# A change to a kernel

A Trainium2 kernel in Tile for eight cores. Each change is traced through the code before it is run; then its result is given, and at the end why.

## The inputs

From the reference program:

~~~python
kernel_name = 'mk_macaron_d2_jaxref_r8_d865b0'
~~~

The reference program's inputs, by name, type and shape, before any split over the cores:

~~~text
L0_attn_x: bfloat16 [8, 256, 128]
L0_attn_Wq: bfloat16 [128, 128]
L0_attn_Wk: bfloat16 [128, 128]
L0_attn_Wv: bfloat16 [128, 128]
L0_attn_Wo: bfloat16 [128, 128]
L0_attn_Wbeta: bfloat16 [16, 128]
L0_attn_rms_weight: bfloat16 [128]
L0_ffn_gate_w: bfloat16 [8, 128]
L0_ffn_gate_b: bfloat16 [8]
L0_ffn_w1: bfloat16 [8, 128, 512]
L0_ffn_b1: bfloat16 [8, 512]
L0_ffn_w2: bfloat16 [8, 512, 128]
L0_ffn_b2: bfloat16 [8, 128]
L1_attn_w_qkv: bfloat16 [128, 384]
L1_attn_w_out: bfloat16 [128, 128]
L1_attn_b_out: bfloat16 [128]
L1_attn_gamma: bfloat16 [128]
L1_attn_beta: bfloat16 [128]
L1_ffn_Wg: bfloat16 [128, 8]
L1_ffn_W1: bfloat16 [8, 128, 256]
L1_ffn_W2: bfloat16 [8, 256, 128]
~~~

## The kernel

This version passes the check below. Parts that the changes do not touch are left out, as marked.

~~~python
import ml_dtypes
import numpy as np
from concourse import bass, mybir
F32 = mybir.dt.float32
BF = mybir.dt.bfloat16
A = mybir.AluOpType
AF = mybir.ActivationFunctionType
AX = mybir.AxisListType
NC8 = [list(range(8))]
def input_shard_spec():
    return {"L0_attn_x": (("core_a", "core_b", "hbm"), None, None)}
def kernel(tc, ins, outs):
    nc = tc.nc
    V, S, G, PE = nc.vector, nc.scalar, nc.gpsimd, nc.tensor
    cand = np.array([-1, -2, -3, -4, -6, -8, -11, -14, -18, -22, -27, -32, -38, -44, -50, -58], dtype=np.float64)
    t0 = np.tile((2.0 ** cand[::-1]), 8).astype(np.float32)
    tab = np.zeros((128, 20), np.float64)
    tab[:, 0] = t0
    edges = np.concatenate([[0.0], 2.0 ** cand[::-1], [1.0]])
    c1 = np.tile(np.arange(1, 17), 8)
    for r in range(1, 6):
        tab[:, 3 + r] = c1 * 16.0 ** -r
# ... lines 23 to 31 left out
    maskd_c = np.tile(np.kron(-np.eye(8), np.ones((8, 1))), (2, 1))
# ... lines 33 to 37 left out
    for nl in range(4):
# ... lines 39 to 42 left out
    with ExitStack() as st:
# ... lines 44 to 47 left out
        py = st.enter_context(tc.psum_pool(name="py", bufs=1))
        pm = st.enter_context(tc.psum_pool(name="pm", bufs=1))
        dp = st.enter_context(tc.tile_pool(name="dram", bufs=1, space=bass.MemoryType.DRAM))
        def ct(shape, dt, name):
            return cp.tile(shape, dt, name=name)
# ... lines 53 to 92 left out
        def bc(name, key):
            r = ct([128, 128], BF, name)
            nc.gpsimd.dma_start(out=r[:], in_=ins[key][:].partition_broadcast(128))
            return r
# ... lines 97 to 99 left out
        ident = ct([128, 128], BF, "ident")
        V.tensor_copy(ident[:], identf)
        blkb = ct([128, 128], BF, "blkb")
        trib = ct([128, 128], BF, "trib")
# ... lines 104 to 106 left out
        def mt(shape, dt=F32, tag="m"):
            cnt[0] += 1
            return pm.tile(shape, dt, name=f"pm{cnt[0]}", tag=tag)
        def at(shape, dt, tag):
            cnt[0] += 1
            return cur[0].tile(shape, dt, name=f"a_{tag}_{cnt[0]}", tag="a_" + tag)
        def hps(shape, dt):
            cnt[0] += 1
            return ph.tile(shape, dt, name=f"hx{cnt[0]}", tag="h")
        def pyt(i, shape, dt):
            cnt[0] += 1
            return py.tile(shape, dt, name=f"pyx{cnt[0]}", offset=2048 * i)
        def py2(shape, dt, tag):
            cnt[0] += 1
            k_ = py2i[0] % 2
            py2i[0] += 1
            return py.tile(shape, dt, name=f"pz{cnt[0]}", offset=4096 * k_)
        py2i = [0]
        cur = [None]
        def wt(shape, dt, tag):
            cnt[0] += 1
            return wp.tile(shape, dt, name=f"{tag}_{cnt[0]}", tag=tag)
# ... lines 129 to 133 left out
        p = mt([128, 32], BF)
        PE.transpose(p[:], b1r[:], ident[:32, :32])
        V.tensor_copy(b1T[:], p[:])
        x = ct([128, 2, 128], F32, "x")
# ... lines 138 to 141 left out
        V.memset(eps6[:], 1e-6 * 2.0 ** -40)
        def rsqrt(dst, src, eps):
            if eps is None:
                S.activation(out=dst, in_=src, func=AF.Ln)
            else:
                S.activation(out=dst, in_=src, func=AF.Ln, bias=eps5[:, 0:1])
            S.activation(out=dst, in_=dst, func=AF.Exp, scale=-0.5)
        def stats(src):
            mv, rs = [], []
            for T in range(2):
                stt = wt([128, 6], F32, f"bnst{T}")
                m_ = wt([128, 2], F32, f"bnmv{T}")
                V.bn_stats(out=stt[:], in_=src[:, T, :])
                V.bn_aggr(out=m_[:], in_=stt[:])
                mv.append(m_)
# ... lines 157 to 164 left out
        V.memset(wz[:], 1.0)
        def warm_pe(n):
            if n:
                p = mt([128, 512], F32)
                for _ in range(n):
                    PE.matmul(p[:], lhsT=wz[:, 0:128], rhs=wz[:], start=True, stop=True)
        def ln_T(src, want_f32=True, warm=0):
            xn = wt([128, 2, 128], F32, "xn")
            mv, rs = stats(src)
            warm_pe(warm)
            ps = []
            for T in range(2):
                V.tensor_scalar(out=xn[:, T, :], in0=src[:, T, :], scalar1=mv[T][:, 0:1], scalar2=rs[T][:, 0:1],
                                op0=A.subtract, op1=A.mult)
                p = hps([128, 128], F32)
                PE.transpose(p[:], xn[:, T, :], identf)
                ps.append(p)
            xT = wt([128, 256], BF, "xT")
            if not want_f32:
                V.tensor_copy(xT[:, 0:128], ps[0][:])
                S.copy(xT[:, 128:256], ps[1][:])
                return xn, xT, None
            xTf = wt([128, 256], F32, "xTf")
            V.tensor_copy(xTf[:, 0:128], ps[0][:])
            S.copy(xTf[:, 128:256], ps[1][:])
            V.tensor_copy(xT[:, 128:256], ps[1][:])
            S.copy(xT[:, 0:128], ps[0][:])
            return xn, xT, xTf
        def logits(xTf, gT):
            lp = mt([128, 2, 8], F32)
            for T in range(2):
                PE.matmul(lp[:, T, :], lhsT=xTf[:, T * 128:(T + 1) * 128], rhs=gT[:], start=True, stop=True)
            return lp
        def softmax(lg, extra=None):
# ... lines 199 to 212 left out
        def hid_mm(xT, Wa, e, c2, bank=None):
            cnt[0] += 1
            hp = hps([128, 2, 256], F32) if bank is None else pyt(bank, [128, 2, 256], F32)
            for i in range(2):
                c = c2 * 2 + i
                PE.matmul(hp[:, i, :], lhsT=Wa[:, e, c * 128:(c + 1) * 128], rhs=xT[:], start=True, stop=True)
            return hp
        def hid_act(hp, e, c2, bias, k):
            cnt[0] += 1
            hs = w2p.tile([128, 2, 256], BF, name=f"hs{cnt[0]}", tag="hs")
# ... lines 223 to 225 left out
            for i in range(2):
                c = e * 4 + c2 * 2 + i
                if k % 3 != 1:
                    S.activation(out=hs[:, i, :], in_=hp[:, i, :], func=AF.Relu, bias=bias[:, c:c + 1])
                else:
                    V.tensor_scalar(out=hs[:, i, :], in0=hp[:, i, :], scalar1=bias[:, c:c + 1], scalar2=0.0, op0=A.add, op1=A.max)
            return hs
        def ffn0(warm, hook=None):
# ... lines 234 to 242 left out
            def extra(s8):
                V.tensor_tensor(out=mk[:], in0=lg[:], in1=s8[:, :, 1:2].broadcast_to([128, 2, 8]), op=A.is_ge)
                hs[1] = hid_act(hp[1], 0, 1, b1T, 1)
# ... lines 246 to 250 left out
            for e in range(8):
                y = pyt(e % 2, [128, 2, 128], F32)
                for T in range(2):
                    for c in range(4):
# ... lines 255 to 269 left out
                if e == 5:
                    bp = mt([128, 2, 128], F32)
                    for T in range(2):
                        PE.matmul(bp[:, T, :], lhsT=gT[:, T * 128:(T + 1) * 128], rhs=b2[:], start=True, stop=True)
                    V.tensor_tensor(out=x[:], in0=x[:], in1=bp[:], op=A.add)
                if e == 5 and hook:
                    hook()
        def ffn1(dst):
# ... lines 278 to 287 left out
            mine = cur[0].tile([128, 256], F32, name=f"mine{cnt[0]}", tag=f"mine{cnt[0]}")
            every = cur[0].tile([128, 8, 256], F32, name=f"every{cnt[0]}", tag=f"every{cnt[0]}")
            for T in range(2):
                p = mt([128, 128], F32) if T else pyt(3, [128, 128], F32)
                PE.transpose(p[:], prep[:, T].rearrange("p a b -> p (a b)"), identf)
                V.tensor_copy(mine[:, T * 128:T * 128 + 128], p[:])
# ... lines 294 to 305 left out
            for e in range(8):
                if e % 2 == 0:
                    y = pyt(e // 2, [128, 2, 2, 128], F32)
                if e + 3 < 8:
                    hp[e + 3] = hid_mm(xT, W1, e + 3, 0)
# ... lines 311 to 317 left out
            NV = 1072
            NA = 2048 - NV
# ... lines 320 to 324 left out
            for rnd in range(6):
# ... lines 326 to 328 left out
                V.tensor_scalar(out=ge[:], in0=ev[:, :NV], scalar1=tD, scalar2=NA / 2.0 - 255.5,
                                op0=A.is_ge, op1=A.add, accum_out=cn[:])
                rr = wt([128, 1], BF if 0 < rnd < 5 else F32, f"rr{rnd}")
                if 0 < rnd < 5:
                    pd, pa = pyt(rnd % 2, [128, 1], F32), pyt(2 + rnd % 2, [128, 1], F32)
                    for t_ in (pd, pa):
                        PE.matmul(t_[:], lhsT=identf, rhs=B_[:, rnd:rnd + 1], start=True, stop=False, skip_group_check=True)
                        for q in range(1, rnd):
                            PE.matmul(t_[:], lhsT=bls[q - 1][:], rhs=rrs[q][:], start=False, stop=False, skip_group_check=True)
                V.scalar_tensor_tensor(out=rr[:], in0=ca[:], scalar=0.5, in1=cn[:], op0=A.mult, op1=A.is_le)
                rrs.append(rr)
                if rnd == 0:
                    rf = wt([128, 2], F32, "rf")
                    V.tensor_scalar(out=rf[:], in0=tabs[:, 2:4], scalar1=rr[:, 0:1], scalar2=None, op0=A.mult)
                    cpn = pyt(0, [128, 2], F32)
                    PE.matmul(cpn[:], lhsT=blks, rhs=rf[:], start=True, stop=True)
                    w_ = wt([128, 1], BF, "w_")
                    V.tensor_scalar(out=w_[:], in0=cpn[:, 1:2], scalar1=float(2.0 ** -58), scalar2=None, op0=A.add)
# ... lines 347 to 354 left out
                    B_ = wt([128, 5], F32, "B_")
# ... lines 356 to 362 left out
                elif rnd < 5:
                    for t_ in (pd, pa):
                        PE.matmul(t_[:], lhsT=bls[rnd - 1][:], rhs=rr[:], start=False, stop=True, skip_group_check=True)
                    tS = wt([128, 1], F32, f"tS{rnd % 2}")
                    S.copy(tS[:], pa[:])
                    tD, tA = pd[:, 0:1], tS[:, 0:1]
                else:
                    lo16 = wt([128, 1], F32, "lo16")
                    S.activation(out=lo16[:], in_=tA, func=AF.Identity, scale=1.0 / 16.0, bias=ds[:, 1:2])
# ... lines 372 to 375 left out
            tp = mt([128, 8], F32)
            PE.matmul(tp[:], lhsT=ones[:], rhs=lob[:], start=True, stop=True)
            f = wt([128, 2, 8], F32, "f")
            V.tensor_tensor(out=f[:], in0=pr[:], in1=tp[:].unsqueeze(1).broadcast_to([128, 2, 8]), op=A.is_ge)
# ... lines 380 to 386 left out
            for T in range(2):
                yo = mt([128, 128], F32) if T else hps([128, 128], F32)
                for e in range(8):
                    if e in (2, 5, 7):
                        S.activation(out=dg[:, T, e], in_=ident[:], func=AF.Copy, scale=g[:, T, e:e + 1])
                    else:
                        V.tensor_scalar(out=dg[:, T, e], in0=ident[:], scalar1=g[:, T, e:e + 1], scalar2=None, op0=A.mult)
                    PE.matmul(yo[:], lhsT=dg[:, T, e], rhs=ysb[:, e, T, :], start=(e == 0), stop=(e == 7))
                if T == 0:
# ... lines 396 to 398 left out
        def silu_from(ps, out):
            th = wt([128, 2, 128], F32, "th")
            S.activation(out=th[:], in_=ps, func=AF.Exp, scale=-1.0)
            V.tensor_scalar(out=th[:], in0=th[:], scalar1=1.0, scalar2=None, op0=A.add)
            V.reciprocal(th[:], th[:])
            V.tensor_tensor(out=out, in0=th[:], in1=ps, op=A.mult)
        def attn0():
            xn, xT, _ = ln_T(x, False)
            xTb = xT[:].rearrange("p (a j t) -> p t a j", a=2, t=4)
            zp = [pyt(hh, [128, 4, 128], F32) for hh in range(2)]
            for t in range(8):
                for g in range(4):
                    PE.matmul(zp[t // 4][32 * g:32 * g + 32, t % 4, 0:100], lhsT=xTb[:, t // 2, t % 2], rhs=Wcat[:, g, :],
                              start=True, stop=True, tile_position=(0, 32 * g))
            H = [slice(0, 4), slice(4, 8)]
            ek = at([128, 8, 36], F32, "ek")
# ... lines 415 to 454 left out
            for s_ in range(7):
                n_ = 7 - s_
                o_ = off[s_]
                V.tensor_copy(kgt[:, :, o_:o_ + n_], kb[:, :, s_ + 1:8])
                (S.copy if s_ < 5 else V.tensor_copy)(kgs[:, :, o_:o_ + n_], kb[:, :, s_:s_ + 1].broadcast_to([128, 32, n_]))
            K = at([128, 8, 4, 8], F32, "K")
            V.tensor_tensor(out=K[:], in0=kv4, in1=nr[:].unsqueeze(3).broadcast_to([128, 8, 4, 8]), op=A.mult)
            Vv = at([128, 8, 4, 8], F32, "Vv")
            for hh in range(2):
                V.tensor_tensor(out=Vv[:, H[hh]].rearrange("p t n h -> p t (n h)"), in0=sgv[:, H[hh]], in1=zp[hh][:, :, 68:100], op=A.mult)
                S.copy(zq[:, H[hh]], zp[hh][:, :, 36:68])
            BK = at([128, 8, 4, 8], F32, "BK")
            G.tensor_tensor(out=BK[:], in0=K[:], in1=sgk[:, :, 32:36].unsqueeze(3).broadcast_to([128, 8, 4, 8]), op=A.mult)
            R = at([128, 8, 4, 8], F32, "R")
            S.copy(R[:], Vv[:])
            z1 = at([128, 7, 4, 8], F32, "z1")
            z2 = at([128, 7, 4, 8], F32, "z2")
            for s_ in range(7):
                n_ = 7 - s_
                a_, b_ = z1[:, 0:n_], z2[:, 0:n_]
                G.tensor_tensor(out=a_, in0=K[:, s_ + 1:8], in1=R[:, s_:s_ + 1].broadcast_to([128, n_, 4, 8]), op=A.mult)
                G.tensor_tensor(out=a_[:, :, :, 0:4], in0=a_[:, :, :, 0:4], in1=a_[:, :, :, 4:8], op=A.add)
                G.tensor_tensor(out=a_[:, :, :, 0:2], in0=a_[:, :, :, 0:2], in1=a_[:, :, :, 2:4], op=A.add)
                G.tensor_tensor(out=a_[:, :, :, 0], in0=a_[:, :, :, 0], in1=a_[:, :, :, 1], op=A.add)
                G.tensor_tensor(out=b_, in0=BK[:, s_:s_ + 1].broadcast_to([128, n_, 4, 8]), in1=a_[:, :, :, 0:1].broadcast_to([128, n_, 4, 8]), op=A.mult)
                G.tensor_tensor(out=R[:, s_ + 1:8], in0=R[:, s_ + 1:8], in1=b_, op=A.subtract)
            pr_ = at([128, 32, 32], BF, "gpr")
            V.tensor_tensor(out=pr_[:], in0=kgt[:], in1=kgs[:], op=A.mult)
            Gt = at([128, 4, 28], F32, "Gt")
            V.tensor_reduce(out=Gt[:], in_=pr_[:].rearrange("p (h n) r -> p n r h", n=4)[:, :, 0:28, :], axis=AX.X, op=A.add)
            KT = [at([128, 8, 128], BF, f"KT{i}") for i in range(2)]
            for i, src in enumerate((kgt, kgs)):
                p = hps([128, 8, 128], BF)
                for h in range(8):
                    PE.transpose(p[:, h, :], src[:, 4 * h:4 * h + 4, :].rearrange("p n r -> p (n r)"), ident[:])
                S.copy(KT[i][:], p[:])
            Stf = at([128, 4, 32, 64], BF, "Csb")[:].rearrange("p g j c -> p (g j c)")[:, 0:24 * 128].rearrange("p (i x) -> p i x", x=128)
            def st_chunk(q):
                i0, i1 = 8 * q, min(8 * q + 8, 28)
                p = pyt(q, [128, 8, 128], BF)
                for i in range(i0, i1):
                    PE.transpose(p[:, i - i0, :], Sm[:, i].rearrange("p n c -> p (n c)"), ident[:])
                if q < 3:
                    S.copy(Stf[:, i0:i1], p[:])
                for nl in range(4):
                    o_ = 32 * nl
                    dst = St[o_:o_ + 32, o_ + i0:o_ + i1, :]
                    if q < 3:
                        nc.sync.dma_start(out=dst, in_=Stf[o_:o_ + 32, i0:i1, :])
                    else:
                        S.copy(dst, p[o_:o_ + 32, 0:i1 - i0])
            GtT = Gt[:].rearrange("p n r -> p r n")
            for s_ in range(1, 7):
# ... lines 508 to 510 left out
                for r in range(s_):
# ... lines 512 to 517 left out
                    if len(pend) > 1 or r == s_ - 1:
                        while len(pend) > (0 if r == s_ - 1 else 1):
                            w, tm = pend.pop(0)
                            V.tensor_tensor(out=rows[:, :, :, 0:w], in0=rows[:, :, :, 0:w], in1=tm[:, 0:n_, :, 0:w], op=A.subtract)
                if s_ in (1, 2, 4, 6):
                    st_chunk((1, 2, 4, 6).index(s_))
            BKr = at([128, 8, 4, 8, 8], BF, "BKr")
            def rep_bk(ts):
                for t in ts:
                    S.copy(BKr[:, t], BK[:, t].unsqueeze(3).broadcast_to([128, 4, 8, 8]))
            rep_bk(range(4))
            Qh = at([128, 8, 4, 8], BF, "Qh")
            kb4 = kb[:].rearrange("p (h n) t -> p h n t", n=4)
            for h in range(8):
                w = 8 - h
                qp = at([128, 8, 4, 8], BF, f"qp{h % 2}")
                V.tensor_tensor(out=qp[:, 0:w], in0=kb4[:, h].unsqueeze(1).broadcast_to([128, w, 4, 8]), in1=kb4[:, h:8], op=A.mult)
                with nc.allow_low_precision("block outer products feed a bf16 matmul"):
                    V.tensor_reduce(out=Qh[:, h, :, h:8], in_=qp[:, 0:w].rearrange("p d n t -> p n d t"), axis=AX.X, op=A.add)
            for h in range(1, 8):
                S.copy(Qh[:, h, :, 0:h], Qh[:, 0:h, :, h].rearrange("p h n -> p n h"))
            QT = at([32, 8, 128], BF, "QT")
            p = hps([32, 8, 128], BF)
            for h in range(8):
                PE.transpose(p[:, h, :], Qh[:, h].rearrange("p n d -> p (n d)"), ident[:])
            S.copy(QT[:], p[:])
            KK = at([128, 8, 8, 128], BF, "KK")
            for h in range(8):
                V.tensor_tensor(out=KK[:, h], in0=KT[0][:, h, :].unsqueeze(1).broadcast_to([128, 8, 128]), in1=KT[1][:], op=A.mult)
            Csb = at([128, 4, 32, 64], BF, "Csb")
            Cx = Csb[:].rearrange("p g j c -> p (g j) c")
            KKv = KK[:].rearrange("p h d x -> p (h d) x")
            def c_chunk(q):
                jc, gh = q // 2, q % 2
                cp = pyt(q % 4, [128, 2, 4, 64], F32)
                for gl in range(2):
                    for jl in range(4):
                        x_ = (2 * gh + gl) * 32 + jc * 4 + jl
                        PE.matmul(cp[:, gl, jl, :], lhsT=St[:, :, x_], rhs=KKv[:, :, x_], start=True, stop=True)
                (S.copy if q % 2 == 0 or q < 5 else V.tensor_copy)(Csb[:, 2 * gh:2 * gh + 2, jc * 4:jc * 4 + 4, :], cp[:])
            Qx = at([128, 4, 16, 32], BF, "Qx")
            QTv = QT[:].rearrange("p h (a b j) -> p b h a j", a=2, b=2)
            for nl in range(4):
                p = hps([128, 16, 32], F32)
                for b_ in range(2):
                    PE.matmul(p[64 * b_:64 * b_ + 64], lhsT=rq_t[:, nl, :], rhs=QTv[:, b_], start=True, stop=True, tile_position=(0, 64 * b_))
                S.copy(Qx[:, nl], p[:])
            rep_bk(range(4, 8))
            warm_pe(8)
            SQc = [at([128, 8, 4, 16, 4], BF, f"SQ{i}") for i in range(2)]
            def build_sq(jc, ds, eng=V):
                for d in ds:
                    o_ = SQc[jc % 2][:, d].rearrange("p n a j -> p (n a) j")
                    i_ = Qx[:].rearrange("p n a j -> p (n a) j")[:, :, jc * 4:jc * 4 + 4]
                    if eng is S:
                        S.activation(out=o_, in_=i_, func=AF.Copy, scale=maskd[:, d:d + 1])
                    else:
                        V.tensor_scalar(out=o_, in0=i_, scalar1=maskd[:, d:d + 1], scalar2=None, op0=A.mult)
            build_sq(0, range(8))
            for q in range(8):
                c_chunk(q)
            Rb = at([128, 8, 4, 8], BF, "Rb")
            S.copy(Rb[:], R[:])
            Pd = at([128, 8, 4, 8, 8], BF, "Pd")
            for th in range(2):
                V.tensor_tensor(out=Pd[:, 4 * th:4 * th + 4].rearrange("p t n h d -> p (t n) h d"),
                                in0=BKr[:, 4 * th:4 * th + 4].rearrange("p t n h d -> p (t n) h d"),
                                in1=Rb[:, 4 * th:4 * th + 4].rearrange("p t n d -> p (t n) d").unsqueeze(2).broadcast_to([128, 16, 8, 8]), op=A.mult)
            for q in range(8, 16):
                c_chunk(q)
            nrq = at([128, 8, 4], F32, "nrq")
            sgq = at([128, 8, 32], F32, "sgq")
            tq_ = at([128, 8, 4, 8], F32, "tqq")
            Qr = at([128, 8, 4, 8, 8], BF, "Qr")
            Kb = at([128, 8, 4, 8], BF, "Kb")
            tkv = at([128, 7, 4, 8, 10], BF, "tkv")
            G.tensor_copy(Kb[:], K[:])
            G.tensor_scalar(out=tkv[:, :, :, :, 8], in0=Vv[:, 0:7], scalar1=-1.0, scalar2=None, op0=A.mult)
            SEQ = {2: (0,), 6: (1,), 8: (2,), 14: (4,), 15: (5,), 18: (6,), 19: (7,)}
            for k in range(8):
                SEQ[22 + k] = (8 + k,)
            def q_act(j):
                for i in SEQ.get(j, ()):
                    q_op(i)
            def q_op(i):
                if i == 0:
                    S.activation(out=sgq[:], in_=zq[:], func=AF.Exp, scale=-1.0)
                    G.tensor_scalar(out=sgq[:], in0=sgq[:], scalar1=float(2.0 ** 100), scalar2=1.0, op0=A.min, op1=A.add)
                elif i == 1:
                    S.activation(out=sgq[:], in_=sgq[:], func=AF.Ln)
                elif i == 2:
                    S.activation(out=sgq[:], in_=sgq[:], func=AF.Exp, scale=-1.0)
                    G.tensor_tensor(out=zq[:], in0=zq[:], in1=sgq[:], op=A.mult)
                    q4 = zq[:].rearrange("p t (n h) -> p t n h", h=8)
                    G.tensor_tensor(out=tq_[:], in0=q4, in1=q4, op=A.mult)
                    G.tensor_tensor(out=tq_[:, :, :, 0:4], in0=tq_[:, :, :, 0:4], in1=tq_[:, :, :, 4:8], op=A.add)
                    G.tensor_tensor(out=tq_[:, :, :, 0:2], in0=tq_[:, :, :, 0:2], in1=tq_[:, :, :, 2:4], op=A.add)
                    G.tensor_tensor(out=nrq[:], in0=tq_[:, :, :, 0], in1=tq_[:, :, :, 1], op=A.add)
                    G.tensor_scalar(out=nrq[:], in0=nrq[:], scalar1=float(2.0 ** -60), scalar2=None, op0=A.max)
                elif i == 4:
                    S.activation(out=nrq[:], in_=nrq[:], func=AF.Ln)
                elif i == 5:
                    S.activation(out=nrq[:], in_=nrq[:], func=AF.Exp, scale=0.5)
                    G.tensor_scalar(out=nrq[:], in0=nrq[:], scalar1=1e-6, scalar2=None, op0=A.add)
                elif i == 6:
                    S.activation(out=nrq[:], in_=nrq[:], func=AF.Ln)
                elif i == 7:
                    S.activation(out=nrq[:], in_=nrq[:], func=AF.Exp, scale=-1.0)
                    q4 = zq[:].rearrange("p t (n h) -> p t n h", h=8)
                    G.tensor_tensor(out=tq_[:], in0=q4, in1=nrq[:].unsqueeze(3).broadcast_to([128, 8, 4, 8]), op=A.mult)
                elif 8 <= i < 16:
                    t = i - 8
                    S.activation(out=Qr[:, t], in_=tq_[:, t].unsqueeze(3).broadcast_to([128, 4, 8, 8]), func=AF.Copy)
            Ms = [at([128, 4, 8, 8], BF, f"M{i}") for i in range(3)]
            M = Ms[0]
            pT = at([128, 4, 2, 32], F32, "pT")
            sth = at([128, 4, 2, 32], BF, "sth")
            cA = hps([128, 4, 2], F32)
            cB = hps([128, 4, 2], F32)
            Psb = [at([128, 4, 8, 64], BF, f"Psb{i}") for i in range(2)]
            pps = {}
            def build_q(jc, nls):
                SQv = SQc[jc % 2][:].rearrange("p d n a j -> p n (a j) d")
                for nl in nls:
                    pps[jc, nl] = pyt(nl, [128, 8, 2, 4, 8], F32)
                    PE.matmul(pps[jc, nl][:].rearrange("p h a j d -> p (h a j) d"), lhsT=ident[:], rhs=SQv[:, nl],
                              start=True, stop=False, skip_group_check=True)
            def build_p(jc):
                for jl in range(4):
                    for g in range(4):
                        o_ = 64 * (g % 2)
                        x_ = g * 32 + jc * 4 + jl
                        for nl in range(4):
                            PE.matmul(pps[jc, nl][o_:o_ + 64, :, g // 2, jl, :], lhsT=Cx[32 * nl:32 * nl + 32, x_, :],
                                      rhs=KKv[32 * nl:32 * nl + 32, :, x_], start=False, stop=(jl == 3 and g >= 2),
                                      tile_position=(32 * nl, o_), skip_group_check=True)
            def evac(jc, nls, eng):
                for nl in nls:
                    dst = Psb[jc % 2][:, nl].rearrange("p a (h d) -> p a h d", d=8)
                    src = pps[jc, nl][:].rearrange("p h a j d -> p (a j) h d")
                    if eng is S:
                        S.copy(dst, src)
                    else:
                        V.tensor_copy(dst, src)
            def chain_mm(j):
                P_ = Psb[(j // 4) % 2]
                for nl in range(4):
                    for gp in range(2):
                        for b_, cc_ in ((0, cA), (1, cB)):
                            o_ = 64 * b_
                            PE.matmul(cc_[o_:o_ + 64, nl, gp:gp + 1], lhsT=P_[o_:o_ + 64, nl, gp * 4 + j % 4, :], rhs=sth[o_:o_ + 64, nl, gp, j:j + 1],
                                      start=(j == 1 and nl == 0 and gp == 0), stop=True, tile_position=(o_, o_), skip_group_check=True)
            def chain_add(j):
                for o_, cc_ in ((0, cA), (64, cB)):
                    V.tensor_tensor(out=sth[o_:o_ + 64, :, :, j + 1], in0=cc_[o_:o_ + 64], in1=pT[o_:o_ + 64, :, :, j], op=A.add)
            triv = trib[:].rearrange("p (a b j) -> p b a j", a=2, b=2)
            p = mt([128, 4, 2, 32], F32)
            for nl in range(4):
                for t in range(8):
                    for b_ in range(2):
                        PE.matmul(p[64 * b_:64 * b_ + 64, nl], lhsT=Pd[:, t, nl].rearrange("p h d -> p (h d)"), rhs=triv[:, b_],
                                  start=(t == 0), stop=(t == 7), tile_position=(0, 64 * b_), skip_group_check=True)
            V.tensor_copy(pT[:], p[:])
            V.memset(sth[:, :, :, 0], 0.0)
            V.tensor_copy(sth[:, :, :, 1], pT[:, :, :, 0])
            build_sq(1, range(8))
            build_q(0, range(4))
            build_p(0)
            evac(0, (0, 1, 2), S)
            evac(0, (3,), V)
            warm = mt([128, 512], F32)
            for jc in range(8):
                if jc == 7:
                    prep_wo()
                for jl in range(4):
                    j = jc * 4 + jl
                    if 0 < j < 31:
                        chain_mm(j)
                    if jc < 7:
                        if jl == 0:
                            build_q(jc + 1, range(4) if jc == 0 else (2, 3))
                        elif jl == 1:
                            build_p(jc + 1)
                        elif jl == 2:
                            for _ in range(2):
                                PE.matmul(warm[:], lhsT=ident[:], rhs=KK[:, 0, 0:4, :], start=True, stop=True)
                        elif jc < 6:
                            build_q(jc + 2, (0, 1))
                    if 0 < j < 31:
                        chain_add(j)
                    q_act(j)
                    if jc < 7 and jl == 1:
                        evac(jc + 1, range(4), S)
                    if jc < 6 and jl < 3:
                        build_sq(jc + 2, ((0, 1, 2), (3, 4, 5), (6, 7))[jl])
            mps = [hps([128, 4, 64], F32) for _ in range(2)]
            for gp in range(2):
                for nl in range(4):
                    for b_ in range(2):
                        g, o_ = 2 * gp + b_, 64 * b_
                        PE.matmul(mps[b_][32 * g:32 * g + 32, nl, :], lhsT=sth[o_:o_ + 64, nl, gp, :], rhs=ident[o_:o_ + 64, o_:o_ + 64],
                                  start=True, stop=True, tile_position=(o_, 32 * g))
            for g in range(4):
                dst, src = M[32 * g:32 * g + 32].rearrange("p n h d -> p n (h d)"), mps[g % 2][32 * g:32 * g + 32]
                if g % 2:
                    S.copy(dst, src)
                else:
                    V.tensor_copy(dst, src)
            O = at([128, 8, 4, 8], BF, "O")
            Ov = O[:].rearrange("p t n d -> p t (n d)")
            ssm = at([128, 8], F32, "ssm")
            op = [hps([32, 4, 128], F32), hps([32, 4, 128], F32)]
            r_ = at([128, 4, 8], BF, "r_")
            to = at([128, 4, 8, 8], BF, "to")
            OT = [at([32, 4, 32, 4], BF, f"OT{T}") for T in range(2)]
            lss = at([128, 2, 32, 4], F32, "lss")
            rms = at([128, 2], F32, "rms")
            p2 = [pyt(T, [128, 128], F32) for T in range(2)]
            pss = [pyt(2 + T, [128, 1], F32) for T in range(2)]
            def tail(T):
                V.tensor_tensor(out=lss[:, T], in0=gmask.rearrange("p (j t) -> p j t", t=4),
                                in1=ssm[:, T:8:2].unsqueeze(1).broadcast_to([128, 32, 4]), op=A.mult)
                PE.matmul(pss[T][:], lhsT=lss[:, T].rearrange("p j t -> p (j t)"), rhs=ones[:, 0:1], start=True, stop=True)
                for g in range(4):
                    PE.matmul(p2[T][:], lhsT=OT[T][:, g].rearrange("p j t -> p (j t)"), rhs=woT[:, g, :], start=(g == 0), stop=(g == 3))
                S.activation(out=rms[:, T:T + 1], in_=pss[T][:], func=AF.Ln, scale=2.0 ** -47, bias=eps6[:, 0:1])
                S.activation(out=rms[:, T:T + 1], in_=rms[:, T:T + 1], func=AF.Exp, scale=-0.5)
                V.scalar_tensor_tensor(out=x[:, T], in0=p2[T][:], scalar=rms[:, T:T + 1], in1=x[:, T], op0=A.mult, op1=A.add)
            with nc.allow_low_precision("the state at a block's start is bf16 already"):
                for t in range(8):
                    Mt = Ms[t % 3]
                    tq = at([128, 4, 8, 8], BF, f"tq{t % 2}")
                    def o1():
                        V.tensor_tensor(out=tq[:], in0=Mt[:], in1=Qr[:, t], op=A.mult)
                    def o2(k):
                        V.tensor_tensor(out=tq[:, :, 0:k], in0=tq[:, :, 0:k], in1=tq[:, :, k:2 * k], op=A.add)
                    def o3():
                        V.tensor_tensor(out=O[:, t], in0=tq[:, :, 0], in1=tq[:, :, 1], op=A.add)
                        PE.matmul(op[t % 2][:, t // 2], lhsT=Ov[:, t], rhs=ident[:], start=True, stop=True)
                        jk = at([128, 32], F32, "jk")
                        S.activation(out=jk[:], in_=Ov[:, t], func=AF.Square, accum_out=ssm[:, t:t + 1])
                        S.copy(OT[t % 2][:, :, :, t // 2].rearrange("p g j -> p (g j)"), op[t % 2][:, t // 2])
                    if t == 7:
                        o1()
# ... lines 762 to 775 left out
        def attn1():
# ... lines 777 to 782 left out
            for gr in range(4):
                p = hps([128, 2, 256], F32) if gr < 3 else pyt(2, [128, 2, 256], F32)
                for i, w in enumerate((wqp, wkp)):
                    PE.matmul(p[:, i], lhsT=w[:, gr].rearrange("p a b -> p (a b)"), rhs=xT[:], start=True, stop=True)
                (V.tensor_copy if gr % 2 else S.copy)(qk[:, gr], p[:])
            va = wt([128, 2, 16, 9], BF, "va")
            G.memset(va[:], 1.0)
            p = mt([128, 2, 16, 8], F32)
            for T in range(2):
                PE.matmul(p[:, T].rearrange("p a b -> p (a b)"), lhsT=xT[:, T * 128:(T + 1) * 128],
                          rhs=wv[:].rearrange("p a b -> p (a b)"), start=True, stop=True)
            V.tensor_copy(va[:, :, :, 0:8], p[:])
            oav = [pyt(T, [128, 16, 9], F32) for T in range(2)]
            wsb = {}
            def score(n):
                gr, sl = n // 4, n % 4
                sp = hps([128, 2, 256], F32) if n % 6 < 3 else mt([128, 2, 256], F32) if n % 6 == 3 else pyt(n % 6 - 2, [128, 2, 256], F32)
                for kt in range(2):
                    PE.matmul(sp[:, kt, :], lhsT=qk[32 * sl:32 * sl + 32, gr, 1, kt * 128:(kt + 1) * 128],
                              rhs=qk[32 * sl:32 * sl + 32, gr, 0, :], start=True, stop=True, tile_position=(32 * sl, 0))
                cnt[0] += 1
                w_ = wsb[n] = w2p.tile([128, 2, 256], BF, name=f"ws{cnt[0]}", tag="hs")
                if n % 2 == 0 or n == 7:
                    S.activation(out=w_[:], in_=sp[:], func=AF.Relu, scale=float(8 ** -0.5))
                else:
                    V.tensor_scalar(out=w_[:], in0=sp[:], scalar1=float(8 ** -0.5), scalar2=0.0, op0=A.mult, op1=A.max)
            def av(n):
                for T in range(2):
                    for kt in range(2):
                        PE.matmul(oav[T][:, n, :], lhsT=wsb[n][:, kt, T * 128:(T + 1) * 128], rhs=va[:, kt, n, :],
                                  start=(kt == 0), stop=(kt == 1))
# ... lines 814 to 828 left out
            for T in range(2):
                V.tensor_tensor(out=ob[:, T], in0=oav[T][:, :, 0:8], in1=rds[T][:].unsqueeze(2).broadcast_to([128, 16, 8]), op=A.mult)
                p = hps([128, 128], BF)
                PE.transpose(p[:], ob[:, T].rearrange("p a b -> p (a b)"), ident[:])
                (S.copy if T else V.tensor_copy)(oT[:, T * 128:T * 128 + 128], p[:])
            for T in range(2):
                p2 = mt([128, 128], F32) if T else hps([128, 128], F32)
                PE.matmul(p2[:], lhsT=oT[:, T * 128:(T + 1) * 128], rhs=wout[:], start=True, stop=True)
                V.tensor_tensor(out=y[:, T], in0=xnb[:, T], in1=p2[:], op=A.add)
            mv, rs = stats(y)
# ... lines 839 to 841 left out
        MS = mybir.EngineType
        Wcat = ct([128, 4, 100], BF, "Wcat")
        woT = ct([32, 4, 128], BF, "woT")
        def prep_w():
            for i, c0 in ((1, 0), (0, 36), (2, 68)):
                p = mt([128, 128], BF)
                PE.transpose(p[:], wraw[:, i, :], ident[:])
                S.copy(Wcat[:, :, c0:c0 + 32], p[:].rearrange("p (g c) -> p g c", g=4))
            p = mt([128, 16], BF)
            PE.transpose(p[:], wbr[:], ident[:16, :16])
            S.copy(Wcat[:, :, 32:36], p[:].rearrange("p (g c) -> p g c", g=4))
        with tc.manual_schedule(engines={MS.PE, MS.DVE, MS.Activation}):
            ffn0(0, prep_w)
        def prep_wo():
            p = mt([32, 4, 128], BF)
            for g in range(4):
                PE.transpose(p[:, g, :], wraw[:, 3, 32 * g:32 * g + 32], ident[:])
            V.scalar_tensor_tensor(out=woT[:], in0=p[:], scalar=2.0 ** -20, in1=rmsw[:].unsqueeze(2).broadcast_to([32, 4, 128]), op0=A.mult, op1=A.mult)
        Sm = ct([128, 28, 4, 32], BF, "Sm")
        G.memset(Sm[:], 0.0)
        for nl in range(4):
            G.memset(Sm[:].rearrange("p a n b -> p (a n b)")[:, nl * 32:nl * 32 + 27 * 129 + 1:129], 1.0)
        St = ct([128, 128, 128], BF, "St")
        G.memset(St[:], 0.0)
# ... lines 866 to 868 left out
        G.tensor_copy(blkb[:], blks)
        G.tensor_copy(trib[:], tri_t)
        WgT = ct([128, 8], F32, "WgT")
        G.tensor_copy(WgT[:], Wg[:])
# ... lines 873 to 886 left out
        cur[0] = st.enter_context(tc.tile_pool(name="f1", bufs=1, reuse_waits="tile"))
        W1 = cur[0].tile([128, 8, 256], BF, name="W1")
        nc.sync.dma_start(out=W1[:], in_=ins["L1_ffn_W1"][:, :, :].rearrange("e d h -> d e h"))
        W2 = cur[0].tile([128, 8, 2, 128], BF, name="W2")
# ... lines 891 to 904 left out
~~~

## The check

Each version is built for the chip and then run in the instruction-level simulator with its race detector on. The run must end, and the outputs must be finite and agree with the reference within bounds. A version can fail by a data race, a semaphore race, a deadlock, NaN or inf, wrong values, a read of memory that it has not written, or a refusal by the build. The simulator fills memory that was never written with NaN and refuses most reads of bytes that still belong to an earlier tile. Tile gives a tile its slot at its first write; tiles of one tag take their slots in the order in which the code first writes them, while other ready work may be reordered; a deadlock over slots is found when the kernel is built. The race detector takes semaphore waits and drains, with what follows from them, as order. Queue order serves between TensorE's matmuls and transposes, except in the row-tile case below; on another engine it does not order a compute instruction's write after an earlier compute instruction's read, whatever the distance. It also counts as data races, when nothing orders them, two engines on one PSUM bank and 32-partition quadrant, reads included; two matmuls from different row tiles of one tiling mode into one bank and quadrant; and two Pool instructions in which different Q7 cores both read or both write the same 16 partitions, the cores being counted from each operand's start partition. A wait on an engine's compute instruction covers its earlier compute instructions. Most reads of SBUF or PSUM bytes last written under another tensor's name are refused, padding included.

## Change 1, to the kernel above

~~~diff
--- before.py
+++ after.py
@@ -563,7 +563,8 @@
                     PE.matmul(p[64 * b_:64 * b_ + 64], lhsT=rq_t[:, nl, :], rhs=QTv[:, b_], start=True, stop=True, tile_position=(0, 64 * b_))
                 S.copy(Qx[:, nl], p[:])
             rep_bk(range(4, 8))
-            warm_pe(8)
+            Rb = at([128, 8, 4, 8], BF, "Rb")
+            S.copy(Rb[:], R[:])
             SQc = [at([128, 8, 4, 16, 4], BF, f"SQ{i}") for i in range(2)]
             def build_sq(jc, ds, eng=V):
                 for d in ds:
@@ -574,16 +575,15 @@
                     else:
                         V.tensor_scalar(out=o_, in0=i_, scalar1=maskd[:, d:d + 1], scalar2=None, op0=A.mult)
             build_sq(0, range(8))
-            for q in range(8):
+            build_sq(1, range(8))
+            for q in range(6):
                 c_chunk(q)
-            Rb = at([128, 8, 4, 8], BF, "Rb")
-            S.copy(Rb[:], R[:])
             Pd = at([128, 8, 4, 8, 8], BF, "Pd")
             for th in range(2):
                 V.tensor_tensor(out=Pd[:, 4 * th:4 * th + 4].rearrange("p t n h d -> p (t n) h d"),
                                 in0=BKr[:, 4 * th:4 * th + 4].rearrange("p t n h d -> p (t n) h d"),
                                 in1=Rb[:, 4 * th:4 * th + 4].rearrange("p t n d -> p (t n) d").unsqueeze(2).broadcast_to([128, 16, 8, 8]), op=A.mult)
-            for q in range(8, 16):
+            for q in range(6, 16):
                 c_chunk(q)
             nrq = at([128, 8, 4], F32, "nrq")
             sgq = at([128, 8, 32], F32, "sgq")
@@ -631,9 +631,9 @@
             Ms = [at([128, 4, 8, 8], BF, f"M{i}") for i in range(3)]
             M = Ms[0]
             pT = at([128, 4, 2, 32], F32, "pT")
-            sth = at([128, 4, 2, 32], BF, "sth")
-            cA = hps([128, 4, 2], F32)
-            cB = hps([128, 4, 2], F32)
+            sth = at([128, 4, 2, 2, 32], BF, "sth")
+            G.memset(sth[:], 0.0)
+            cc_ = hps([128, 4, 2, 2], F32)
             Psb = [at([128, 4, 8, 64], BF, f"Psb{i}") for i in range(2)]
             pps = {}
             def build_q(jc, nls):
@@ -662,29 +662,28 @@
             def chain_mm(j):
                 P_ = Psb[(j // 4) % 2]
                 for nl in range(4):
-                    for gp in range(2):
-                        for b_, cc_ in ((0, cA), (1, cB)):
-                            o_ = 64 * b_
-                            PE.matmul(cc_[o_:o_ + 64, nl, gp:gp + 1], lhsT=P_[o_:o_ + 64, nl, gp * 4 + j % 4, :], rhs=sth[o_:o_ + 64, nl, gp, j:j + 1],
-                                      start=(j == 1 and nl == 0 and gp == 0), stop=True, tile_position=(o_, o_), skip_group_check=True)
+                    PE.matmul(cc_[:, nl].rearrange("p a b -> p (a b)"), lhsT=P_[:, nl, j % 4:8:4, :], rhs=sth[:, nl, :, :, j],
+                              start=(j == 1 and nl == 0), stop=True, skip_group_check=True)
             def chain_add(j):
-                for o_, cc_ in ((0, cA), (64, cB)):
-                    V.tensor_tensor(out=sth[o_:o_ + 64, :, :, j + 1], in0=cc_[o_:o_ + 64], in1=pT[o_:o_ + 64, :, :, j], op=A.add)
-            triv = trib[:].rearrange("p (a b j) -> p b a j", a=2, b=2)
+                for a_ in range(2):
+                    for b_ in range(2):
+                        i_, o_ = slice(64 * a_, 64 * a_ + 64), slice(64 * b_, 64 * b_ + 64)
+                        V.tensor_tensor(out=sth[o_, :, a_, b_, j + 1], in0=cc_[i_, :, a_, b_], in1=pT[i_, :, b_, j], op=A.add)
+            triv = trib[:].rearrange("p (a bj) -> p a bj", a=2)
+            build_q(0, range(4))
+            build_p(0)
+            evac(0, (0, 1), S)
+            evac(0, (2, 3), V)
             p = mt([128, 4, 2, 32], F32)
             for nl in range(4):
                 for t in range(8):
-                    for b_ in range(2):
-                        PE.matmul(p[64 * b_:64 * b_ + 64, nl], lhsT=Pd[:, t, nl].rearrange("p h d -> p (h d)"), rhs=triv[:, b_],
-                                  start=(t == 0), stop=(t == 7), tile_position=(0, 64 * b_), skip_group_check=True)
+                    for a_ in range(2):
+                        PE.matmul(p[64 * a_:64 * a_ + 64, nl], lhsT=Pd[:, t, nl].rearrange("p h d -> p (h d)"), rhs=triv[:, a_],
+                                  start=(t == 0), stop=(t == 7), tile_position=(0, 64 * a_), skip_group_check=True)
             V.tensor_copy(pT[:], p[:])
-            V.memset(sth[:, :, :, 0], 0.0)
-            V.tensor_copy(sth[:, :, :, 1], pT[:, :, :, 0])
-            build_sq(1, range(8))
-            build_q(0, range(4))
-            build_p(0)
-            evac(0, (0, 1, 2), S)
-            evac(0, (3,), V)
+            for a_ in range(2):
+                for b_ in range(2):
+                    V.tensor_copy(sth[64 * b_:64 * b_ + 64, :, a_, b_, 1], pT[64 * a_:64 * a_ + 64, :, b_, 0])
             warm = mt([128, 512], F32)
             for jc in range(8):
                 if jc == 7:
@@ -709,13 +708,15 @@
                     if jc < 7 and jl == 1:
                         evac(jc + 1, range(4), S)
                     if jc < 6 and jl < 3:
-                        build_sq(jc + 2, ((0, 1, 2), (3, 4, 5), (6, 7))[jl])
+                        build_sq(jc + 2, range(0 if jc == 0 and jl == 0 else 2 * jl + 2, 2 * jl + 4))
+                    if jc < 5 and jl == 3:
+                        build_sq(jc + 3, (0, 1))
             mps = [hps([128, 4, 64], F32) for _ in range(2)]
             for gp in range(2):
                 for nl in range(4):
                     for b_ in range(2):
                         g, o_ = 2 * gp + b_, 64 * b_
-                        PE.matmul(mps[b_][32 * g:32 * g + 32, nl, :], lhsT=sth[o_:o_ + 64, nl, gp, :], rhs=ident[o_:o_ + 64, o_:o_ + 64],
+                        PE.matmul(mps[b_][32 * g:32 * g + 32, nl, :], lhsT=sth[o_:o_ + 64, nl, gp, b_, :], rhs=ident[o_:o_ + 64, o_:o_ + 64],
                                   start=True, stop=True, tile_position=(o_, 32 * g))
             for g in range(4):
                 dst, src = M[32 * g:32 * g + 32].rearrange("p n h d -> p n (h d)"), mps[g % 2][32 * g:32 * g + 32]
~~~

### Trace

1. The hunks, in order.
   - Hunk 1 drops `warm_pe(8)` (one "m" tile, eight matmuls from `wz`) and moves `Rb` and its copy there.
   - Hunk 2 moves `build_sq(1)` early and splits the `c_chunk` calls 6 and 10 around `Pd`.
   - Hunk 3 makes `sth` [128,4,2,2,32], zeroes it on Pool, and replaces `cA`, `cB` by one "h" tile `cc_` [128,4,2,2].
   - Hunk 4 makes `chain_mm` one matmul per `nl` over all 128 rows and columns. `chain_add` becomes four adds. `triv` is split by `a`, `pT` has its halves by `a`, and the first `build_q`, `build_p` and `evac` go before the `p` matmuls.
   - Hunk 5 spreads `build_sq` over four slots, two steps at a time.
   - Hunk 5 also indexes `sth` with `b_` in the `mps` matmuls.

2. Hunk 1. Does anything read what `warm_pe` wrote? Its tile is local to the helper, so no. The next "m" tile is `p`, whose first matmuls have `start=(t == 0)`, so no bits left by the warm matmuls are needed. `Rb` reads `R`, whose last write is the Pool loop's `G.tensor_tensor(out=R[:, s_ + 1:8] ...`, earlier in the code. That loop takes `K`, `BK` and `S.copy(R[:], Vv[:])`, all written earlier. No ScalarE instruction after the moved copy feeds it, so no cycle arises.

3. Hunk 2. `Pd` reads all of `BKr`, whose halves come from `rep_bk(range(4))` and `rep_bk(range(4, 8))`, both before it. `c_chunk(q)` takes py bank q%4: calls 4 and 5 wait for the copies of 0 and 1; 6 and 7 follow `Pd`. Call 5 is copied by VectorE before `Pd`, as before. All sixteen calls still precede `build_p(0)`, so every `Cx` column is written before it is read.

4. Layout of `pT`. With `triv[:, a_]` of [128,64] = (b, j), the matmul writes `p[64a:64a+64, nl]`, [2,32], 64 rows of (h d). So `pT[64a.., nl, b, j]` holds what the old code kept at `[64b.., nl, a, j]`. The seed writes `sth[64b.., :, a, b, 1]` from `pT[64a.., :, b, 0]`: the same state element. `start` at t=0 for `nl`=1 clears the bank's bits again, but `nl`=0 is then complete, and only bits are cleared, not data. The two column tiles use different quadrants.

5. `chain_mm` by hand at j=1. `P_[:, nl, 1:8:4, :]` takes indices 1 and 5, giving [128,2,64], 128 stationary columns (a', c). The moving operand is `sth[:, nl, :, :, 1]`, [128,2,2]. Column (a,b) is nonzero only on rows 64b to 64b+63, so output (a',c),(a,b) is half b's matrix a' applied to state (a,b). The wanted element is a'=a, at rows 64a. `chain_add` reads `cc_[64a.., :, a, b]` and writes `sth[64b.., :, a, b, 2]`: correct. At j=14 the slice is 2:8:4, indices 2 and 6; at j=30 likewise, and the add writes column 31.

6. Are the other elements safe in the sum? The cross rows a'≠a are accumulated and never read. The zero half multiplies the other half of `Psb`, which `evac` writes on all 128 partitions, so the terms are zero times finite. Zeros come from `G.memset(sth[:], 0.0)`, under that name and before any other write to it. Column 0 keeps that zero for `mps`.

7. Accumulation bits. `start=(j == 1 and nl == 0)` clears the whole bank on all four quadrants, and sets columns 0 to 3. For `nl` 1 to 3 the bits are clear, so those matmuls overwrite. At j=2 all sixteen columns are set and the product adds. Is that sum over j intended? The old code also had `start` only at j=1 for each of `cA`, `cB`, with `pT` formed through the triangular table, so both versions add a running sum to a running sum. The Trainium skill's PSUM page gives this overwrite-where-clear, add-where-set rule. No row tile is used on `cc_` now, so queue order serves between its matmuls.

8. Operand legality. `chain_add` has one PSUM input, `cc_`, and one SBUF input, `pT`, both starting at 64a; the output may start at 64b. With a single SBUF tensor input, the pair that can hang the Vector engine, as its page describes, is not formed. Outputs are bf16 in SBUF. The copies that seed `sth` have one input. The stationary operand has two free dimensions, steps 256 and 1; it starts at partition 0 and steps one row in dim 0, and later dims are element steps along the partition, which the SBUF page permits. The printed code elsewhere flattens its lhsT, so a builder check on this form remains a risk that cannot be shown. Moving and output counts are both 4.

9. Ordering of the chain. `chain_mm(j+1)` reads all four (a,b) columns at j+1, so it needs all four adds of j, and each add reads `cc_` before that. VectorE and TensorE therefore alternate on the bank through true dependencies, and Tile emits the waits. Pool's clear of `sth` is ordered before the VectorE seeds by a write-after-write dependency. All Pool operands start at partition 0, so core ownership does not shift.

10. `build_sq` schedule. jc=0, jl=0: d 0 to 3 for chunk 2; jl=1: 4, 5; jl=2: 6, 7; then `build_q(2, (0, 1))` at jl=3 reads a complete `SQc[0]`. After it, `build_sq(3, (0, 1))` writes `SQc[1]`; is chunk 1 fully read? `build_q(1, range(4))` ran at jl=0, so it is. At jc=3: d 2, 3 of chunk 5 at jl=0, its 0, 1 having come at jc=2, jl=3; at jl=3 it starts chunk 6 in `SQc[0]`, last read by `build_q(4, (2, 3))` at jc=3, jl=0. At jc=4, jl=3 it writes d 0, 1 of chunk 7, and jc=5 completes it before `build_q(7, (0, 1))`. Every d of chunks 2 to 7 is written once.

11. Slots. "h": `cc_` replaces two tiles; `mps` and `op` then follow in the same order. "m": `p`, `warm`, then `prep_wo`'s tile at jc=7, after `warm`'s last use at jc=6. py: `build_q(0)` waits only for the copies of `c_chunk` 12 to 15. On PE the order is now `build_q(0)`, `build_p(0)`, `p`; on DVE `evac(0, (2, 3), V)`, then the `pT` copy, then the seeds. Each waits only on earlier work, so no cycle is found. `sth` grows 512 bytes per partition, which is small.

12. Hunk 5, the `mps` matmuls. `lhsT=sth[64b.., nl, gp, b, :]` is [64,32] with K=64, the block that `chain_add` fills for a=gp. Each `mps[b_]` still takes a single row tile, so two row tiles never share a bank.

13. Weighing: no fault was found. The riskiest new access is the full-array `chain_mm` with its block-structured `sth`, closed by `G.memset(sth[:], 0.0)` and by the matching halves in `in0=cc_[i_, :, a_, b_]`. What is left is chiefly a refusal of the two-dimensional stationary operand. The forecast is that the version passes.

Verdict before the run: it passes the check (chance of passing: 80 in 100).

### Result

The version was refused by the build.

~~~text
AssertionError: matmul: the stationary operand (lhsT) lowers to [[2048, 128], [256, 2], [1, 64]], which must be a [K, M] pattern with exactly one free dimension (got 3 dims including the partition dim); slice or rearrange lhsT so its free dims merge (the compiler back end: "RHS AP can only have one free dimension")
~~~

## Trying a fix

Step 8 already left this risk open. In `lhsT=P_[:, nl, j % 4:8:4, :]`, `[256, 2]` is the 4-slot jump between the gp halves and `[1, 64]` one matrix; `[2048, 128]` is the partitions. This repair makes the two matrices adjacent: (j, gp) order is carried from `SQc` through `pps` to `Psb`.

~~~diff
--- before.py
+++ after.py
@@ -566,9 +566,9 @@
             Rb = at([128, 8, 4, 8], BF, "Rb")
             S.copy(Rb[:], R[:])
-            SQc = [at([128, 8, 4, 16, 4], BF, f"SQ{i}") for i in range(2)]
+            SQc = [at([128, 8, 4, 8, 8], BF, f"SQ{i}") for i in range(2)]
             def build_sq(jc, ds, eng=V):
                 for d in ds:
-                    o_ = SQc[jc % 2][:, d].rearrange("p n a j -> p (n a) j")
-                    i_ = Qx[:].rearrange("p n a j -> p (n a) j")[:, :, jc * 4:jc * 4 + 4]
+                    o_ = SQc[jc % 2][:, d].rearrange("p n h (j a) -> p (n h) a j", a=2)
+                    i_ = Qx[:].rearrange("p n (h a) j -> p (n h) a j", a=2)[:, :, :, jc * 4:jc * 4 + 4]
                     if eng is S:
                         S.activation(out=o_, in_=i_, func=AF.Copy, scale=maskd[:, d:d + 1])
@@ -638,7 +638,7 @@
             pps = {}
             def build_q(jc, nls):
-                SQv = SQc[jc % 2][:].rearrange("p d n a j -> p n (a j) d")
+                SQv = SQc[jc % 2][:].rearrange("p d n h x -> p n (h x) d")
                 for nl in nls:
-                    pps[jc, nl] = pyt(nl, [128, 8, 2, 4, 8], F32)
+                    pps[jc, nl] = pyt(nl, [128, 8, 4, 2, 8], F32)
                     PE.matmul(pps[jc, nl][:].rearrange("p h a j d -> p (h a j) d"), lhsT=ident[:], rhs=SQv[:, nl],
                               start=True, stop=False, skip_group_check=True)
@@ -649,5 +649,5 @@
                         x_ = g * 32 + jc * 4 + jl
                         for nl in range(4):
-                            PE.matmul(pps[jc, nl][o_:o_ + 64, :, g // 2, jl, :], lhsT=Cx[32 * nl:32 * nl + 32, x_, :],
+                            PE.matmul(pps[jc, nl][o_:o_ + 64, :, jl, g // 2, :], lhsT=Cx[32 * nl:32 * nl + 32, x_, :],
                                       rhs=KKv[32 * nl:32 * nl + 32, :, x_], start=False, stop=(jl == 3 and g >= 2),
                                       tile_position=(32 * nl, o_), skip_group_check=True)
@@ -655,5 +655,5 @@
                 for nl in nls:
                     dst = Psb[jc % 2][:, nl].rearrange("p a (h d) -> p a h d", d=8)
-                    src = pps[jc, nl][:].rearrange("p h a j d -> p (a j) h d")
+                    src = pps[jc, nl][:].rearrange("p h j a d -> p (j a) h d")
                     if eng is S:
                         S.copy(dst, src)
@@ -663,5 +663,5 @@
                 P_ = Psb[(j // 4) % 2]
                 for nl in range(4):
-                    PE.matmul(cc_[:, nl].rearrange("p a b -> p (a b)"), lhsT=P_[:, nl, j % 4:8:4, :], rhs=sth[:, nl, :, :, j],
+                    PE.matmul(cc_[:, nl].rearrange("p a b -> p (a b)"), lhsT=P_[:, nl, 2 * (j % 4):2 * (j % 4) + 2, :].rearrange("p a c -> p (a c)"), rhs=sth[:, nl, :, :, j],
                               start=(j == 1 and nl == 0), stop=True, skip_group_check=True)
             def chain_add(j):
~~~

The slice now starts at element 128 times `j % 4` and flattens to one dimension of 128 columns. Tile sizes and instruction counts stay; the flattened output of `build_q` follows storage order and needs no edit. `build_sq` gains a third free dimension, 32 by 2 by 4 on both sides, and the evacuation keeps three. Every printed reader of the three layouts agrees. The remaining risk is a fault of the full-array chain that the refusal hid. Chance of passing: 83 in 100.

The patched version passed the check.

The run confirms that the merged operand is accepted and that the values agree; it was not run on a chip. The patch cures the refusal and adds no order. `build_sq` gives up its unit-step bf16 output, now written with an innermost step of 2. `build_q` still labels the axes `h a j d` although they are stored as h, j, a, d; that is harmless, since it keeps storage order.

## Why change 1 failed

The deciding rule comes from the build's message, not from a skill page: in a plain matmul (no `perf_mode=DoubleRow`) a stationary operand must have exactly one free dimension once its free dims merge. The two here, each of more than one element, would merge only if the outer step equalled the inner step times the inner count. The removed code met it, because it took one index, `gp * 4 + j % 4`, and so 64 contiguous elements for each matmul. The patched operand really is one run of 128, so the check is not merely quieted.

On a chip. The build refuses this version, so no program exists and nothing reaches a chip.

The trace in hindsight. Step 8 went wrong. It worked out the exact shape, "two free dimensions, steps 256 and 1", then tested it only against the SBUF page's rule that later dims are element steps along the partition. That page governs where an operand's elements lie, which does not settle how many free dimensions a stationary operand may have. The step left "a builder check on this form" as a risk, and step 13 named it as the chief one, yet the forecast was a pass.

The printed code gave the hint: stationary operands spanning two axes are flattened, as in `Pd[:, t, nl].rearrange("p h d -> p (h d)")`. Step 8 noticed this but did not ask whether `j % 4:8:4` could be flattened at all. Step 256 against a run of 64 shows that it cannot.

The pass of the patched version bears out the algebra of steps 4 and 5, and the accumulation rule of step 7.

To carry over. When a change widens a matmul's stationary operand to a strided slice over two axes, write out its [step, count] pairs and check that the free dimensions merge into one (outer step = inner step × inner count); the builder here refuses an lhsT that keeps two.
